# Attention phase: layer-norm statistics double-buffered and shortened, prologue splitting moved from Pool to ScalarE and VectorE, K rounding and O evacuation re-timed in the steady loop

A Trainium2 kernel in raw Bass, reviewed for correctness before it was run.

## The reference

~~~python
import numpy as np
import jax
import jax.numpy as jnp
def _softmax(x, axis=-1):
    return jax.nn.softmax(x, axis=axis)
def _gelu(x):
    return jax.nn.gelu(x, approximate=True)
def _silu(x):
    return jax.nn.silu(x)
def _sigmoid(x):
    return jax.nn.sigmoid(x)
def _layernorm(x, axis=-1, eps=1e-05):
    m = jnp.mean(x, axis=axis, keepdims=True)
    v = jnp.var(x, axis=axis, keepdims=True)
    return (x - m) / jnp.sqrt(v + eps)
def _scatter_add(tgt, idx, src, axis=0):
    return tgt.at[idx].add(src)
def _segment_sum(src, seg, n):
    return jax.ops.segment_sum(src, seg, n)
kernel_name = 'mk_xattn_ffn_d1_seqx_r4_3314e6'
def setup_inputs(seed: int=0):
    np.random.seed(seed)
    _w = jnp.asarray
    def _rec_inputs():
        import jax
        import jax.numpy as jnp
        _rk = jax.random.key(seed)
        x = -0.0005207 + 1.001 * jax.random.normal(jax.random.fold_in(_rk, 1), (4, 512, 256), jnp.float32)
        _lenS = 512 - jax.random.randint(jax.random.fold_in(_rk, 7), (4,), 0, max(1, 512 // 4) + 1, jnp.int32)
        _lenS2 = 1024 - jax.random.randint(jax.random.fold_in(_rk, 8), (4,), 0, max(1, 1024 // 4) + 1, jnp.int32)
        _ctx_1024P = jax.random.normal(jax.random.fold_in(_rk, 11), (4, 16, 256), jnp.float32)
        _ctx_1024c = jax.random.dirichlet(jax.random.fold_in(_rk, 511), 0.3 * jnp.ones((16,), jnp.float32), (4, 1024))
        _ctx_1024t = jnp.einsum('bsk,bkd->bsd', _ctx_1024c, _ctx_1024P)
        _ctx_1024t = _ctx_1024t * jax.lax.rsqrt(jnp.mean(jnp.square(_ctx_1024t)) + 1e-12) * 0.953939
        ctx_1024 = -1.52775e-05 + 0.999936 * (_ctx_1024t + 0.3 * jax.random.normal(jax.random.fold_in(_rk, 611), (4, 1024, 256), jnp.float32))
        return (x, ctx_1024)
    x, ctx_1024 = _rec_inputs()
    def _L0_xattn_setup():
        import jax, jax.numpy as jnp
        import numpy as np
        DIM = 256
        HEADS = 16
        DHEAD = 64
        INNER = HEADS * DHEAD
        EPS = 1e-05
        def layer_norm(x, g, b):
            mu = jnp.mean(x, axis=-1, keepdims=True)
            var = jnp.mean(jnp.square(x - mu), axis=-1, keepdims=True)
            return (x - mu) * jax.lax.rsqrt(var + EPS) * g + b
        def apply_rope(x, cos, sin):
            d2 = x.shape[-1] // 2
            x1, x2 = (x[..., :d2], x[..., d2:])
            return jnp.concatenate([x1 * cos - x2 * sin, x2 * cos + x1 * sin], axis=-1)
        key = jax.random.key(seed)
        ks = jax.random.split(key, 10)
        B, N, S = (8, 64, 1024)
        latents = jax.random.normal(ks[0], (B, N, DIM), dtype=jnp.float32)
        context = jax.random.normal(ks[1], (B, S, DIM), dtype=jnp.float32)
        cos = jax.random.uniform(ks[2], (S, DHEAD // 2), dtype=jnp.float32)
        sin = jax.random.uniform(ks[3], (S, DHEAD // 2), dtype=jnp.float32)
        init = lambda k, shp, fan_in: jax.random.normal(k, shp, dtype=jnp.float32) / np.sqrt(fan_in)
        return {'latents': latents, 'context': context, 'cos': cos, 'sin': sin, 'ln_lat_g': jnp.ones((DIM,), jnp.float32), 'ln_lat_b': jnp.zeros((DIM,), jnp.float32), 'ln_ctx_g': jnp.ones((DIM,), jnp.float32), 'ln_ctx_b': jnp.zeros((DIM,), jnp.float32), 'Wq': init(ks[4], (DIM, INNER), DIM), 'Wkv': init(ks[5], (DIM, 2 * INNER), DIM), 'Wo': init(ks[6], (INNER, DIM), INNER), 'bo': jnp.zeros((DIM,), jnp.float32)}
    _L0_xattn_all = _L0_xattn_setup()
    _L0_xattn_in = {k: v for k, v in _L0_xattn_all.items() if k in ('cos', 'sin', 'ln_lat_g', 'ln_lat_b', 'ln_ctx_g', 'ln_ctx_b', 'Wq', 'Wkv', 'Wo', 'bo')}
    del _L0_xattn_all
    def _L0_ffn_setup():
        import jax, jax.numpy as jnp
        import numpy as np
        B, S, D = (4, 1024, 256)
        E, H = (16, 128)
        key = jax.random.key(seed)
        k0, k1, k2, k3 = jax.random.split(key, 4)
        std = 1.0 / np.sqrt(D)
        input_tensor = jax.random.normal(k0, (B, S, D), dtype=jnp.float32)
        expert_sel = jax.random.normal(k1, (E, D), dtype=jnp.float32) * std
        keys = jax.random.normal(k2, (E, D, H), dtype=jnp.float32) * std
        values = jax.random.normal(k3, (E, H, D), dtype=jnp.float32) * (1.0 / np.sqrt(E * H))
        return {'input_tensor': input_tensor, 'expert_sel': expert_sel, 'keys': keys, 'values': values}
    _L0_ffn_all = _L0_ffn_setup()
    _L0_ffn_in = {k: v for k, v in _L0_ffn_all.items() if k in ('expert_sel', 'keys', 'values')}
    del _L0_ffn_all
    return {'x': x, 'ctx_1024': ctx_1024, 'L0_xattn_cos': _L0_xattn_in['cos'], 'L0_xattn_sin': _L0_xattn_in['sin'], 'L0_xattn_ln_lat_g': _L0_xattn_in['ln_lat_g'], 'L0_xattn_ln_lat_b': _L0_xattn_in['ln_lat_b'], 'L0_xattn_ln_ctx_g': _L0_xattn_in['ln_ctx_g'], 'L0_xattn_ln_ctx_b': _L0_xattn_in['ln_ctx_b'], 'L0_xattn_Wq': _L0_xattn_in['Wq'], 'L0_xattn_Wkv': _L0_xattn_in['Wkv'], 'L0_xattn_Wo': _L0_xattn_in['Wo'], 'L0_xattn_bo': _L0_xattn_in['bo'], 'L0_ffn_expert_sel': _L0_ffn_in['expert_sel'], 'L0_ffn_keys': _L0_ffn_in['keys'], 'L0_ffn_values': _L0_ffn_in['values']}
def reference(x, ctx_1024, L0_xattn_cos, L0_xattn_sin, L0_xattn_ln_lat_g, L0_xattn_ln_lat_b, L0_xattn_ln_ctx_g, L0_xattn_ln_ctx_b, L0_xattn_Wq, L0_xattn_Wkv, L0_xattn_Wo, L0_xattn_bo, L0_ffn_expert_sel, L0_ffn_keys, L0_ffn_values):
    import jax
    import jax.numpy as jnp
    def _L0_xattn_ref(latents, context, cos, sin, ln_lat_g, ln_lat_b, ln_ctx_g, ln_ctx_b, Wq, Wkv, Wo, bo):
        import jax, jax.numpy as jnp
        import numpy as np
        DIM = 256
        HEADS = 16
        DHEAD = 64
        INNER = HEADS * DHEAD
        EPS = 1e-05
        def layer_norm(x, g, b):
            mu = jnp.mean(x, axis=-1, keepdims=True)
            var = jnp.mean(jnp.square(x - mu), axis=-1, keepdims=True)
            return (x - mu) * jax.lax.rsqrt(var + EPS) * g + b
        def apply_rope(x, cos, sin):
            d2 = x.shape[-1] // 2
            x1, x2 = (x[..., :d2], x[..., d2:])
            return jnp.concatenate([x1 * cos - x2 * sin, x2 * cos + x1 * sin], axis=-1)
        b, n, _ = latents.shape
        s = context.shape[1]
        lat = layer_norm(latents, ln_lat_g, ln_lat_b)
        ctx = layer_norm(context, ln_ctx_g, ln_ctx_b)
        q = (lat @ Wq).reshape(b, n, HEADS, DHEAD).transpose(0, 2, 1, 3)
        kv = ctx @ Wkv
        k, v = jnp.split(kv, 2, axis=-1)
        k = k.reshape(b, s, HEADS, DHEAD).transpose(0, 2, 1, 3)
        v = v.reshape(b, s, HEADS, DHEAD).transpose(0, 2, 1, 3)
        k = apply_rope(k, cos[None, None], sin[None, None])
        scale = DHEAD ** (-0.5)
        attn = jnp.einsum('bhnd,bhsd->bhns', q, k) * scale
        attn = jnp.clip(attn, -11.0, 11.0)
        attn = jax.nn.softmax(attn, axis=-1)
        out = jnp.einsum('bhns,bhsd->bhnd', attn, v)
        out = out.transpose(0, 2, 1, 3).reshape(b, n, INNER)
        return out @ Wo + bo
    def _L0_ffn_ref(input_tensor, expert_sel, keys, values):
        import jax, jax.numpy as jnp
        import numpy as np
        B, S, D = (4, 1024, 256)
        E, H = (16, 128)
        sel = jax.nn.sigmoid(jnp.einsum('bsd,ed->bse', input_tensor, expert_sel))
        scores = jax.nn.relu(jnp.einsum('bsd,edh->bseh', input_tensor, keys))
        out = jnp.einsum('bseh,ehv,bse->bsv', scores, values, sel)
        return out
    x = x + _L0_xattn_ref(_layernorm(x, axis=-1), ctx_1024, L0_xattn_cos, L0_xattn_sin, L0_xattn_ln_lat_g, L0_xattn_ln_lat_b, L0_xattn_ln_ctx_g, L0_xattn_ln_ctx_b, L0_xattn_Wq, L0_xattn_Wkv, L0_xattn_Wo, L0_xattn_bo)
    x = x + _L0_ffn_ref(_layernorm(x, axis=-1), L0_ffn_expert_sel, L0_ffn_keys, L0_ffn_values)
    return x
_drawn_inputs = setup_inputs
def setup_inputs(seed=0):
    import zlib
    import numpy as np
    out = dict(_drawn_inputs(seed))
    spreads = {'L0_xattn_ln_lat_g': (1.0, 0.6),
     'L0_xattn_ln_lat_b': (0.0, 0.648),
     'L0_xattn_ln_ctx_g': (1.0, 0.2),
     'L0_xattn_ln_ctx_b': (0.0, 0.1),
     'L0_xattn_bo': (0.0, 0.1)}
    factors = {'L0_xattn_cos': 5.676, 'L0_xattn_sin': 5.661}
    for name, (base, spread) in spreads.items():
        noise = np.random.default_rng([zlib.crc32(name.encode()), seed]).standard_normal(out[name].shape)
        drawn = base * np.exp(spread * noise) if base else spread * noise
        out[name] = jnp.asarray(drawn.astype(out[name].dtype))
    for name, factor in factors.items():
        out[name] = (out[name] * factor).astype(out[name].dtype)
    return out
~~~

## The kernel before

This version passed the check below.

Parts that the change does not touch are left out, as marked.

~~~python
from contextlib import ExitStack
import concourse.bass as bass
from concourse import mybir
F32 = mybir.dt.float32
F32R = mybir.dt.float32r
ALU = mybir.AluOpType
ACT = mybir.ActivationFunctionType
P = 128
DMA = 16
B, NQ, D = 4, 512, 256
S = 1024
HEADS, DH = 16, 64
INNER = HEADS * DH
KT = D // P
PAIRS = HEADS // 2
NPAIR = B * PAIRS
STEPS = 8
ALL = B * NQ
EXPERTS, HID = 16, 128
CHUNKS = ALL // 512
EPS = 1e-5
CLIP_HI = 59874.141715197816
CLIP_LO = 1.670170079024566e-05
FIRST_TILES = 9
LAG = 2
POOL_STEPS = (2, 4, 6)
DVE_STEPS = (0, 1, 3, 5, 7)
# ... lines 28 to 33 left out
def attention_phase(nc, x, ctx_in, cosT, sinT, cols, Wq, Wkv, Wo, yT):
    with ExitStack() as st:
        def sb(name, shape, dt=F32):
            return st.enter_context(nc.sbuf_tensor(name, shape, dt))
        def psum(name, shape):
            return st.enter_context(nc.psum_tensor(name, shape, F32))
        def sem(name):
            return st.enter_context(nc.semaphore(name))
        ident = sb("ident", [P, P])
        cos_sb = sb("cos_sb", [P, S])
        sin_sb = sb("sin_sb", [P, S])
        col_sb = sb("col_sb", [P, 10])
        ctx_raw = [sb(f"ctx_raw{i}", [P, D]) for i in range(2)]
        x_raw = [sb(f"x_raw{i}", [64, D]) for i in range(2)]
        bn_c = sb("bn_c", [P, 6])
        bn_x = sb("bn_x", [64, 6])
        mv_c = sb("mv_c", [P, 2])
        mv_x = sb("mv_x", [64, 2])
        rstd_c = sb("rstd_c", [P, 2])
        rx = sb("rx", [64, 7])
        power = sb("power", [P, 1])
        eps = sb("eps", [P, 1])
        carry_pool = sb("carry_pool", [P, 1])
        carry_dve = sb("carry_dve", [P, 1])
        ctx_n = sb("ctx_n", [P, D])
        x_n = sb("x_n", [64, D])
        ctx_t32 = sb("ctx_t32", [P, KT, P])
        x_t32 = sb("x_t32", [P, KT, 64])
        ctxT_hi = sb("ctxT_hi", [P, 2, KT, S], F32R)
        ctxT_lo = sb("ctxT_lo", [P, 2, KT, S], F32R)
        xT_hi = sb("xT_hi", [P, 2, KT, NQ], F32R)
        xT_lo = sb("xT_lo", [P, 2, KT, NQ], F32R)
        WC = 3 * KT * P + D
        w_raw = sb("w_raw", [P, WC])
        w_hi = [sb(f"w_hi{i}", [P, WC], F32R) for i in range(2)]
        w_lo = [sb(f"w_lo{i}", [P, WC], F32R) for i in range(2)]
        k32 = sb("k32", [P, S])
        k_swap = sb("k_swap", [P, S])
        k_stack = [[sb(f"k_stack{i}{h}", [P, S], F32R) for h in range(2)] for i in range(2)]
        q_hi = sb("q_hi", [P, NQ], F32R)
        q_lo = sb("q_lo", [P, NQ], F32R)
# ... lines 75 to 90 left out
        ident_zero = sem("ident_zero")
        ident_ready = sem("ident_ready")
        sin_signed = sem("sin_signed")
        y_zeroed = sem("y_zeroed")
        y_biased = sem("y_biased")
        ones_ready = sem("ones_ready")
        tile_loaded = [sem(f"tile_loaded{i}") for i in range(2)]
        bn_done = sem("bn_done")
        stats_ready = sem("stats_ready")
        rstd_step = sem("rstd_step")
        power_ready = sem("power_ready")
        rstd_ready = sem("rstd_ready")
        normed = sem("normed")
        turned = sem("turned")
        affine_done = sem("affine_done")
        tile_hi = sem("tile_hi")
        tile_split = sem("tile_split")
        w_loaded = sem("w_loaded")
        w_hi_done = sem("w_hi_done")
        w_split = sem("w_split")
        k_projected = sem("k_projected")
        k_evac = sem("k_evac")
        k_swapped = sem("k_swapped")
        k_times = sem("k_times")
        k_roped = sem("k_roped")
        k_hi_done = sem("k_hi_done")
        k_split = sem("k_split")
        q_projected = sem("q_projected")
# ... lines 119 to 155 left out
        def _(sp):
            def load_tile(t):
                slot = t % 2 if isinstance(t, int) else t_slot[0]
                tt = t % (B * STEPS)
                sp.dma_start(ctx_raw[slot][:], ctx_in[bass.ds(tt * P, P), :]).then_inc(tile_loaded[slot], DMA)
                sp.dma_start(x_raw[slot][:], x[bass.ds(tt * 64, 64), :]).then_inc(tile_loaded[slot], DMA)
            t_slot = [0]
            def load_weights(w, has_wo=True):
                wait(sp, w_split, w)
                p = w % PAIRS
                for which, src, off in ((0, Wq, 0), (1, Wkv, 0), (2, Wkv, INNER)):
                    at = which * KT * P
                    sp.dma_start(
                        w_raw[:, at:at + KT * P].rearrange("c (k n) -> c k n", k=KT),
                        src[:, bass.ds(p * P + off, P)].rearrange("(k c) n -> c k n", k=KT),
                    ).then_inc(w_loaded, DMA)
                pw = (w + PAIRS - 2) % PAIRS
                sp.dma_start(w_raw[:, 3 * KT * P:], Wo[bass.ds(pw * P, P), :]).then_inc(w_loaded, DMA)
            def swap_k(p):
                wait(sp, k_evac, 2 * p + 2)
                wait(sp, k_roped, p)
                for q in range(4):
                    a, b = 32 * q, 32 * (q ^ 1)
                    sp.dma_start(k_swap[a:a + 32, :], k32[b:b + 32, :]).then_inc(k_swapped, DMA)
            def stack_q(p, h):
                wait(sp, scores_ready, STEPS * (p - 1) + 4 * (h + 1))
                src = slice(DH * h, DH * h + DH)
                for half in range(2):
# ... lines 184 to 188 left out
            for q in range(4):
                rows = slice(32 * q, 32 * q + 32)
                sp.dma_start(cos_sb[rows, :], cosT).then_inc(consts_loaded, DMA)
                sp.dma_start(sin_sb[rows, :], sinT).then_inc(consts_loaded, DMA)
            sp.dma_start(col_sb[:], cols).then_inc(consts_loaded, DMA)
            load_tile(1)
            load_weights(1)
            for t in range(2, FIRST_TILES + 1):
                sp.wait_ge(normed, 2 * (t - 1))
                load_tile(t)
            load_weights(2)
# ... lines 200 to 202 left out
            stack_q(0, 1)
            def iteration(n, par, project, prep):
                if project:
                    swap_k(n + 1)
# ... lines 207 to 217 left out
                iteration(2 * m, 0, True, True)
                iteration(2 * m + 1, 1, True, True)
            iteration(NPAIR - 2, 0, True, False)
        @block.gpsimd
        def _(pool):
            pool.memset(ident[:], 0.0).then_inc(ident_zero, 1)
            pool.wait_ge(ident_zero, 1)
            pool.affine_select(out=ident[:], in_=ident[:], compare_op=ALU.not_equal, fill=1.0, base=0,
                               pattern=[[-1, P]], channel_multiplier=1).then_inc(ident_ready, 1)
            def rstd(t):
                wait(pool, stats_ready, 2 * t + 2)
                wait(pool, normed, 2 * t)
                pool.tensor_tensor(rstd_c[:, 0:1], mv_c[:, 1:2], eps[:], ALU.add).then_inc(rstd_step, 1)
                pool.tensor_tensor(rx[:, 0:1], mv_x[:, 1:2], eps[0:64, :], ALU.add).then_inc(rstd_step, 1)
                pool.wait_ge(rstd_step, 7 * t + 1)
                pool.tensor_tensor(rstd_c[:, 1:2], rstd_c[:, 0:1], power[:], ALU.pow).then_inc(rstd_ready, 1)
                pool.wait_ge(rstd_step, 7 * t + 2)
                pool.tensor_tensor(rx[:, 1:2], rx[:, 0:1], power[0:64, :], ALU.pow).then_inc(rstd_step, 1)
                pool.wait_ge(rstd_step, 7 * t + 3)
                pool.tensor_tensor(rx[:, 2:3], rx[:, 1:2], rx[:, 1:2], ALU.mult).then_inc(rstd_step, 1)
                pool.wait_ge(rstd_step, 7 * t + 4)
                pool.tensor_tensor(rx[:, 3:4], rx[:, 2:3], mv_x[:, 1:2], ALU.mult).then_inc(rstd_step, 1)
                pool.wait_ge(rstd_step, 7 * t + 5)
                pool.tensor_tensor(rx[:, 4:5], rx[:, 3:4], eps[0:64, :], ALU.add).then_inc(rstd_step, 1)
                pool.wait_ge(rstd_step, 7 * t + 6)
                pool.tensor_tensor(rx[:, 5:6], rx[:, 4:5], power[0:64, :], ALU.pow).then_inc(rstd_step, 1)
                pool.wait_ge(rstd_step, 7 * t + 7)
                pool.tensor_tensor(rx[:, 6:7], rx[:, 5:6], rx[:, 1:2], ALU.mult).then_inc(rstd_ready, 1)
            def split_tile(t):
                wait(pool, affine_done, 4 * t + 4)
                bp = (t // STEPS) % 2
                cs = t % STEPS
                c_hi = ctxT_hi[:, bass.ds(bp, 1), :, bass.ds(cs * P, P)]
                c_lo = ctxT_lo[:, bass.ds(bp, 1), :, bass.ds(cs * P, P)]
                x_hi = xT_hi[:, bass.ds(bp, 1), :, bass.ds(cs * 64, 64)]
                x_lo = xT_lo[:, bass.ds(bp, 1), :, bass.ds(cs * 64, 64)]
                c32 = ctx_t32[:, :, :].rearrange("p (a k) n -> p a k n", a=1)
                x32 = x_t32[:, :, :].rearrange("p (a k) n -> p a k n", a=1)
                pool.tensor_copy(c_hi, c32).then_inc(tile_hi, 1)
                pool.tensor_copy(x_hi, x32).then_inc(tile_hi, 1)
                pool.wait_ge(tile_hi, 2 * t + 2)
                pool.tensor_tensor(c_lo, c32, c_hi, ALU.subtract).then_inc(tile_split, 1)
                pool.tensor_tensor(x_lo, x32, x_hi, ALU.subtract).then_inc(tile_split, 1)
            def round_weights(w, par):
                wait(pool, w_loaded, 4 * DMA * (w + 1))
                wait(pool, v_projected, 2 * (w - 1))
                wait(pool, y_projected, 2 * (w - 3))
                pool.tensor_tensor(carry_pool[:], eps[:], power[:], ALU.add)
                pool.tensor_copy(w_hi[par][:], w_raw[:]).then_inc(w_hi_done, 1)
            def split_weights(w, par):
                pool.wait_ge(w_hi_done, w + 1)
                pool.tensor_tensor(w_lo[par][:], w_raw[:], w_hi[par][:], ALU.subtract).then_inc(w_split, 1)
            pool.memset(power[:], -0.5).then_inc(power_ready, 1)
            pool.memset(eps[:], EPS).then_inc(power_ready, 1)
            pool.wait_ge(power_ready, 2)
            rstd(0)
            round_weights(0, 0)
            split_weights(0, 0)
            rstd(1)
            split_tile(0)
            for t in range(2, FIRST_TILES):
                rstd(t)
                split_tile(t - 1)
            split_tile(FIRST_TILES - 1)
            round_weights(1, 1)
            split_weights(1, 1)
            pool.memset(yT[:, :, :], 0.0).then_inc(y_zeroed, 1)
            for v, fill in ((v_hi, 1.0), (v_lo, 0.0)):
                for i in range(2):
                    middle = raw(v[i]).rearrange("p (t a d) -> p t a d", a=3, d=DH)[:, :, 1, :]
                    pool.memset(middle, fill).then_inc(ones_ready, 1)
            def split_probs(n, s):
                wait(pool, p_hi_done, STEPS * n + s + 1)
                pool.tensor_tensor(p_lo[s % 2][:], probs[s % 2][:], p_hi[s % 2][:],
                                   ALU.subtract).then_inc(p_split_pool, 1)
            def iteration(n, par, project, prep):
                if prep:
                    rstd(n + FIRST_TILES)
                split_probs(n, 2)
                round_weights(n + 2, par)
                split_probs(n, 4)
                split_weights(n + 2, par)
                if prep:
                    split_tile(n + FIRST_TILES)
                split_probs(n, 6)
            iteration(0, 0, True, True)
            iteration(1, 1, True, True)
# ... lines 305 to 310 left out
        def _(pe):
# ... lines 312 to 325 left out
            def turn_tile(t):
                wait(pe, normed, 2 * t + 2)
                for k in range(KT):
                    pe.transpose(job_ps[1][:, k * P:(k + 1) * P], ctx_n[:, k * P:(k + 1) * P], ident[:])
# ... lines 330 to 333 left out
            def project_k(p, par, half):
                wait(pe, tile_split, 2 * (p + STEPS))
                wait(pe, w_split, p + 1)
                wait(pe, y_added, 2 * (p - 2) - 1 + half)
                wait(pe, v_split, 2 * p - 1 + half)
# ... lines 339 to 357 left out
            def project_y(n, par, bank_user):
                wait(pe, o_split, n + 1)
                wait(pe, w_split, n + 3)
                for mt in range(2):
                    if bank_user is not None:
# ... lines 363 to 396 left out
            for t in range(FIRST_TILES):
                wait(pe, affine_done, 4 * t)
                turn_tile(t)
            project_k(0, 0, 0)
            wait(pe, affine_done, 4 * FIRST_TILES)
            project_k(0, 0, 1)
            project_q(0, 0)
# ... lines 404 to 406 left out
            turn_v(0, 1)
            def iteration(n, par, project, prep, first=False):
                nxt = 1 - par
                for s in range(STEPS):
                    scores(n, s, par)
                    if project:
# ... lines 413 to 421 left out
                        if s == 4:
                            if prep:
                                wait(pe, affine_done, 4 * (n + FIRST_TILES) + 4)
                            project_v(n + 1, nxt, 1)
                        if s in (5, 6):
# ... lines 427 to 445 left out
        def _(act):
            def affine(t):
                wait(act, turned, t + 1)
                wait(act, tile_split, 2 * t)
                for k in range(KT):
                    act.activation(ctx_t32[:, k, :], job_ps[1][:, k * P:(k + 1) * P], ACT.Identity,
                                   bias=b_ctx[:, k:k + 1], scale=g_ctx[:, k:k + 1]).then_inc(affine_done, 1)
                for k in range(KT):
                    act.activation(x_t32[:, k, :], job_ps[1][:, 256 + 64 * k:320 + 64 * k], ACT.Identity,
                                   bias=b_lat[:, k:k + 1], scale=g_lat[:, k:k + 1]).then_inc(affine_done, 1)
            def evac_k(p, half):
                wait(act, k_projected, 2 * p + 1 + half)
                wait(act, k_split, 2 * p)
                act.copy(k32[:, half * 512:(half + 1) * 512], job_ps[half][:]).then_inc(k_evac, 1)
            def round_q(p):
                wait(act, q_projected, p + 1)
                for h in range(2):
                    wait(act, q_stacked[h], 4 * DMA * p)
                act.copy(q_hi[:], job_ps[0][:]).then_inc(q_hi_done, 1)
            def evac_v(p, half):
                wait(act, v_projected, 2 * p + 1 + half)
                wait(act, v_turned, 2 * p)
                act.copy(vT32[:, half * 512:(half + 1) * 512], job_ps[half][:]).then_inc(v_evac, 1)
            def round_v(p, par, half):
                wait(act, v_turned, 2 * p + 1 + half)
                wait(act, pv_done, STEPS * (p - 1))
                act.copy(v_part(v_hi[par], slice(4 * half, 4 * half + 4)),
                         job_ps[half][:].rearrange("p (t a d) -> p t a d", t=4, a=2)).then_inc(v_hi_done, 1)
            def round_k(p, par):
                wait(act, k_roped, p + 1)
                wait(act, scores_ready, STEPS * (p - 1))
                for h in range(2):
                    rows = slice(DH * h, DH * h + DH)
                    act.copy(k_stack[par][h][rows, :], k32[rows, :]).then_inc(k_hi_done, 1)
            def exp(n, s):
                g = STEPS * n + s
                wait(act, scores_ready, g + 1)
                wait_split(act, n, s - 2)
                act.activation(probs[s % 2][:], score_ps[s % 2][:], ACT.Exp, scale=DH ** -0.5).then_inc(exp_done, 1)
            def round_probs(n, s):
                g = STEPS * n + s
                wait(act, clipped, g + 1)
                wait(act, pv_done, g - 1)
                act.copy(p_hi[s % 2][:], probs[s % 2][:]).then_inc(p_hi_done, 1)
            def evac_o(n, h):
                wait(act, pv_done, STEPS * n + 4 * h + 4)
                wait(act, o_split, n)
                dst = slice(DH * h, DH * h + DH)
                other = slice(DH * (1 - h), DH * (1 - h) + DH)
                act.copy(o_raw[dst, :], o_ps[h][dst, :]).then_inc(o_evac[h], 1)
                act.copy(den[dst, :], o_ps[h][other, :]).then_inc(o_evac[h], 1)
            act.wait_ge(consts_loaded, 9 * DMA)
            for t in range(FIRST_TILES):
                affine(t)
            evac_k(0, 0)
            evac_k(0, 1)
            round_q(0)
            evac_v(0, 0)
            evac_v(0, 1)
            round_v(0, 0, 0)
            round_v(0, 0, 1)
            round_k(0, 0)
            def iteration(n, par, project, prep, first=False):
                for s in range(STEPS):
                    exp(n, s)
                    if project:
                        if s < 2:
                            evac_k(n + 1, s)
                        if s == 2:
                            round_q(n + 1)
                        if s == 3:
                            if prep:
                                affine(n + FIRST_TILES)
                            evac_v(n + 1, 0)
                        if s == 4:
                            evac_v(n + 1, 1)
                        if s in (5, 6):
                            round_v(n + 1, 1 - par, s - 5)
                        if s == 6:
                            round_k(n + 1, 1 - par)
                    if s == 2 and not first:
                        evac_o(n - 1, 1)
                    if s == 6:
                        evac_o(n, 0)
                    round_probs(n, s)
            iteration(0, 0, True, True, first=True)
            iteration(1, 1, True, True)
            with act.Fori(1, NPAIR // 2 - 1) as m:
                iteration(2 * m, 0, True, True)
                iteration(2 * m + 1, 1, True, True)
            iteration(NPAIR - 2, 0, True, False)
            iteration(NPAIR - 1, 1, False, False)
            evac_o(NPAIR - 1, 1)
        @block.vector
        def _(dve):
            def stats(t, slot):
                wait(dve, tile_loaded[slot], 2 * DMA * (t // 2 + 1))
                wait(dve, normed, 2 * t)
                dve.bn_stats(bn_c[:], ctx_raw[slot][:]).then_inc(bn_done, 1)
                dve.bn_stats(bn_x[:], x_raw[slot][:]).then_inc(bn_done, 1)
                dve.wait_ge(bn_done, 2 * t + 2)
                dve.tensor_copy(carry_dve[:], bn_c[:, 0:1])
                dve.bn_aggr(mv_c[:], bn_c[:]).then_inc(stats_ready, 1)
                dve.bn_aggr(mv_x[:], bn_x[:]).then_inc(stats_ready, 1)
            def normalize(t, slot):
                wait(dve, stats_ready, 2 * t + 2)
                wait(dve, rstd_ready, 2 * t + 2)
                wait(dve, turned, t)
                dve.tensor_scalar(ctx_n[:], ctx_raw[slot][:], mv_c[:, 0:1], rstd_c[:, 1:2],
                                  ALU.subtract, ALU.mult).then_inc(normed, 1)
                dve.tensor_scalar(x_n[:], x_raw[slot][:], mv_x[:, 0:1], rx[:, 6:7],
                                  ALU.subtract, ALU.mult).then_inc(normed, 1)
            def split_q(p):
                wait(dve, q_hi_done, p + 1)
                for h in range(2):
                    wait(dve, q_stacked[h], 4 * DMA * p)
                dve.tensor_tensor(q_lo[:], job_ps[0][:], q_hi[:], ALU.subtract).then_inc(q_split, 1)
            def rope_times(p):
                wait(dve, k_evac, 2 * p + 2)
                wait(dve, k_swapped, 4 * DMA * (p + 1))
                dve.tensor_tensor(k32[:], k32[:], cos_sb[:], ALU.mult).then_inc(k_times, 1)
                dve.tensor_tensor(k_swap[:], k_swap[:], sin_sb[:], ALU.mult).then_inc(k_times, 1)
            def rope_add(p):
                wait(dve, k_times, 2 * p + 2)
                dve.tensor_tensor(k32[:], k32[:], k_swap[:], ALU.add).then_inc(k_roped, 1)
            def split_k(p, par):
                for h in range(2):
                    wait(dve, k_hi_done, 2 * p + 1 + h)
                    rows = slice(DH * h, DH * h + DH)
                    other = slice(DH * (1 - h), DH * (1 - h) + DH)
                    dve.tensor_tensor(k_stack[par][h][other, :], k32[rows, :], k_stack[par][h][rows, :],
                                      ALU.subtract).then_inc(k_split, 1)
            def split_v(p, par, half):
                wait(dve, v_hi_done, 2 * p + 1 + half)
                tiles = slice(4 * half, 4 * half + 4)
                dve.tensor_tensor(v_part(v_lo[par], tiles), job_ps[half][:].rearrange("p (t a d) -> p t a d", t=4, a=2),
                                  v_part(v_hi[par], tiles), ALU.subtract).then_inc(v_split, 1)
            def split_probs(n, s):
                wait(dve, p_hi_done, STEPS * n + s + 1)
                dve.tensor_tensor(p_lo[s % 2][:], probs[s % 2][:], p_hi[s % 2][:],
                                  ALU.subtract).then_inc(p_split_dve, 1)
            def clip(n, s):
                g = STEPS * n + s
# ... lines 589 to 591 left out
            def invert(n, half):
# ... lines 593 to 595 left out
                dve.reciprocal(part, part).then_inc(den_inv, 1)
            def split_o(n):
                wait(dve, den_inv, 2 * n + 2)
                dve.tensor_tensor(o_raw[:], o_raw[:], den[:], ALU.mult).then_inc(o_scaled, 1)
                wait(dve, o_scaled, n + 1)
                wait(dve, y_projected, 2 * n)
                dve.tensor_copy(o_hi[:], o_raw[:]).then_inc(o_hi_done, 1)
                wait(dve, o_hi_done, n + 1)
                dve.tensor_tensor(o_lo[:], o_raw[:], o_hi[:], ALU.subtract).then_inc(o_split, 1)
            def add_y(n, part):
                for mt in range(2):
                    wait(dve, y_projected, 2 * n + 1 + mt)
                    wait(dve, y_added, 2 * n - 1 + mt)
                    acc = yT[:, mt, bass.ds((n // PAIRS) * NQ, NQ)]
                    dve.tensor_tensor(acc, job_ps[mt][:], acc, ALU.add).then_inc(y_added, 1)
            for t in range(FIRST_TILES):
                stats(t, t % 2)
                normalize(t, t % 2)
            dve.wait_ge(consts_loaded, 9 * DMA)
            for q in (0, 2):
                rows = slice(32 * q, 32 * q + 32)
                dve.tensor_scalar(sin_sb[rows, :], sin_sb[rows, :], -1.0, None, ALU.mult).then_inc(sin_signed, 1)
            dve.wait_ge(sin_signed, 2)
            split_q(0)
            rope_times(0)
            rope_add(0)
            split_v(0, 0, 0)
            split_v(0, 0, 1)
            split_k(0, 0)
            dve.wait_ge(y_zeroed, 1)
            for mt in range(2):
                dve.tensor_scalar(yT[:, mt, :], yT[:, mt, :], bo[:, mt:mt + 1], None, ALU.add).then_inc(y_biased, 1)
            dve.wait_ge(y_biased, 2)
            def iteration(n, par, project, prep, first=False):
                for s in range(STEPS):
                    clip(n, s)
                    if s == 0 and prep:
                        stats(n + FIRST_TILES, 1 - par)
                    if s == 1 and prep:
                        normalize(n + FIRST_TILES, 1 - par)
                    if s == 2 and project:
                        split_q(n + 1)
                    if s in (2, 3) and not first:
                        invert(n - 1, s - 2)
                    if s == 4 and project:
                        rope_times(n + 1)
                    if s == 5:
                        if project:
                            rope_add(n + 1)
                        if not first:
                            split_o(n - 1)
                    if s in (5, 6) and project:
                        split_v(n + 1, 1 - par, s - 5)
                    if s == 7:
                        if project:
                            split_k(n + 1, 1 - par)
                        if not first:
                            add_y(n - 1, par)
                    if s in DVE_STEPS:
                        split_probs(n, s)
            iteration(0, 0, True, True, first=True)
            iteration(1, 1, True, True)
            with dve.Fori(1, NPAIR // 2 - 1) as m:
                iteration(2 * m, 0, True, True)
                iteration(2 * m + 1, 1, True, True)
            iteration(NPAIR - 2, 0, True, False)
            iteration(NPAIR - 1, 1, False, False)
            invert(NPAIR - 1, 0)
            invert(NPAIR - 1, 1)
            split_o(NPAIR - 1)
            add_y(NPAIR - 1, 1)
def ffn_phase(nc, x, selT, keys, values, sel_dram, out, yT):
    with ExitStack() as st:
        def sb(name, shape, dt=F32):
            return st.enter_context(nc.sbuf_tensor(name, shape, dt))
        def psum(name, shape):
            return st.enter_context(nc.psum_tensor(name, shape, F32))
        def sem(name):
            return st.enter_context(nc.semaphore(name))
        TILES = ALL // P
        PER = TILES // CHUNKS
        ARING = 4
        FLAG = 3
        GROUP = 4
        GROUPS = EXPERTS // GROUP
# ... lines 681 to 746 left out
        def _(sp):
# ... lines 748 to 753 left out
            for lot in range(4):
                wait(sp, w_split, lot)
                if lot < 2:
                    sp.dma_start(w_raw[:].rearrange("p (e h) -> p e h", h=HID),
# ... lines 758 to 765 left out
            sp.wait_ge(stored, DMA * CHUNKS)
            def load_gates(c, q, slot):
                wait(sp, gated, GROUP * (GROUPS * c + q - 1))
                src = sel_dram[bass.ds(c, 1), GROUP * q:GROUP * q + GROUP, :].rearrange("a e n -> a (e n)")
                sp.dma_start(sel_all[slot][:], src[0, :].partition_broadcast(P)).then_inc(sel_loaded[slot], DMA)
            def store(c):
                for i in range(2):
# ... lines 773 to 776 left out
            load_gates(0, 1, 1)
            def chunk(c, first=False, last=False):
                load_gates(c, 2, 0)
                load_gates(c, 3, 1)
# ... lines 781 to 792 left out
        def _(pool):
            pool.memset(ident[:], 0.0).then_inc(ident_zero, 1)
            pool.wait_ge(ident_zero, 1)
            pool.affine_select(out=ident[:], in_=ident[:], compare_op=ALU.not_equal, fill=1.0, base=0,
                               pattern=[[-1, P]], channel_multiplier=1).then_inc(ident_ready, 1)
            pool.memset(power[:], -0.5).then_inc(power_ready, 1)
            pool.wait_ge(power_ready, 1)
            for t in range(TILES):
                pool.wait_ge(stats_ready, t + 1)
                wait(pool, normed, t - 1)
                pool.tensor_scalar(rstd[t % 2][:, 0:1], mv[t % 2][:, 1:2], EPS, None, ALU.add).then_inc(eps_added, 1)
                pool.wait_ge(eps_added, t + 1)
                pool.tensor_tensor(rstd[t % 2][:, 1:2], rstd[t % 2][:, 0:1], power[:], ALU.pow).then_inc(rstd_ready, 1)
            def split_act(g, e):
                wait(pool, act_hi_done, g + 1)
                pool.tensor_tensor(act_lo[e % ARING][:], act32[e % ARING][:], act_hi[e % ARING][:],
                                   ALU.subtract).then_inc(act_split, 1)
            with pool.Fori(0, CHUNKS) as c:
                for e in range(EXPERTS):
                    split_act(EXPERTS * c + e, e)
        @block.tensor
        def _(pe):
# ... lines 815 to 823 left out
            def turn_x(t):
                pe.wait_ge(normed, t + 1)
                wait(pe, x_split, t - 1)
                for k in range(KT):
# ... lines 828 to 849 left out
            pe.wait_ge(gate_exp, CHUNKS)
            pe.wait_ge(w_split, 4)
            def expert_in(c, g, e):
                wait(pe, gated, g - ARING + 1)
# ... lines 854 to 878 left out
            pe.wait_ge(fin_added, TILES)
            def chunk(c, first=False):
                for e in range(EXPERTS):
                    g = EXPERTS * c + e
# ... lines 883 to 896 left out
        def _(act):
            def round_x(t):
                act.wait_ge(x_turned, t + 1)
                dst = xT_hi[:, :, t * P:(t + 1) * P]
                act.copy(dst, h_ps[t % 2][:, 0:KT * P].rearrange("p (k n) -> p k n", k=KT)).then_inc(x_hi_done, 1)
            def exp_gate(c):
                act.wait_ge(logits_ready, c + 1)
                act.activation(gate[c][:], h_ps[2 + c % 2][0:EXPERTS, :], ACT.Exp, scale=-1.0).then_inc(gate_exp, 1)
            def round_weights(lot):
                act.wait_ge(raw_loaded, DMA * (lot + 1))
                act.copy(lots[lot][0], w_raw[:]).then_inc(w_hi_done, 1)
            for t in range(TILES):
                round_x(t)
# ... lines 910 to 916 left out
            def round_act(g, e):
                act.wait_ge(gated, g + 1)
                wait(act, summed, g - ARING + 1)
                act.copy(act_hi[e % ARING][:], act32[e % ARING][:]).then_inc(act_hi_done, 1)
            def evac_out(c):
                act.wait_ge(summed, EXPERTS * (c + 1))
                for mt in range(2):
                    act.copy(outT[:, mt, :], out_ps[mt][:]).then_inc(out_evac, 1)
            def chunk(c, first=False):
                for e in range(EXPERTS):
                    if e == FLAG and not first:
# ... lines 928 to 934 left out
        def _(dve):
            def residual(t):
                dve.wait_ge(y_turned, t + 1)
                if t % 4 == 0:
                    dve.wait_ge(x_loaded, DMA * 4)
                dve.tensor_tensor(x2[:, t, :], fin_ps[t % 2][:, 0, :], x2[:, t, :], ALU.add).then_inc(fin_added, 1)
                dve.wait_ge(fin_added, t + 1)
                wait(dve, stats_ready, t)
                dve.bn_stats(bn[:], x2[:, t, :]).then_inc(bn_done, 1)
                dve.wait_ge(bn_done, t + 1)
                dve.bn_aggr(mv[t % 2][:], bn[:]).then_inc(stats_ready, 1)
            def normalize(t):
                dve.wait_ge(rstd_ready, t + 1)
                wait(dve, x_turned, t - 1)
                dve.tensor_scalar(x_n[t % 2][:], x2[:, t, :], mv[t % 2][:, 0:1], rstd[t % 2][:, 1:2],
                                  ALU.subtract, ALU.mult).then_inc(normed, 1)
            def split_x(t):
                dve.wait_ge(x_hi_done, t + 1)
                dve.tensor_tensor(xT_lo[:, :, t * P:(t + 1) * P],
                                  h_ps[t % 2][:, 0:KT * P].rearrange("p (k n) -> p k n", k=KT),
                                  xT_hi[:, :, t * P:(t + 1) * P], ALU.subtract).then_inc(x_split, 1)
            def split_weights(lot):
                dve.wait_ge(w_hi_done, lot + 1)
                dve.tensor_tensor(lots[lot][1], w_raw[:], lots[lot][0], ALU.subtract).then_inc(w_split, 1)
            def invert_gate(c):
                dve.wait_ge(gate_exp, c + 1)
                dve.tensor_scalar(gate[c][:], gate[c][:], 1.0, None, ALU.add).then_inc(gate_plus, 1)
                dve.wait_ge(gate_plus, c + 1)
                dve.reciprocal(gate[c][:], gate[c][:]).then_inc(gate_ready, 1)
# ... lines 964 to 969 left out
            dve.tensor_tensor(sel_lo[:, :, 0:EXPERTS], sel_w[:], sel_hi[:, :, 0:EXPERTS],
                              ALU.subtract).then_inc(sel_split, 2)
            residual(0)
            for t in range(TILES):
# ... lines 974 to 999 left out
            def add_out(c):
                for i in range(2):
                    dve.wait_ge(out_turned, 2 * c + i + 1)
                    dve.wait_ge(stored, DMA * (CHUNKS + 2 * c))
                    dve.tensor_tensor(x_out[i][:], fin_ps[i][:], x2[:, bass.ds(c * PER + 2 * i, 2), :],
                                      ALU.add).then_inc(fin_added, 1)
            def chunk(c, first=False):
                for e in range(EXPERTS):
                    gate_h(c, e)
# ... lines 1009 to 1014 left out
def build(nc, x, ctx_in, cosT, sinT, cols, Wq, Wkv, Wo, selT, keys, values, out, sel_dram):
    with ExitStack() as st:
        yT = st.enter_context(nc.sbuf_tensor("yT", [P, 2, ALL], F32))
        attention_phase(nc, x, ctx_in, cosT, sinT, cols, Wq, Wkv, Wo, yT)
        ffn_phase(nc, x, selT, keys, values, sel_dram, out, yT)
def kernel(x, ctx_1024, L0_xattn_cos, L0_xattn_sin, L0_xattn_ln_lat_g, L0_xattn_ln_lat_b, L0_xattn_ln_ctx_g,
# ... lines 1021 to 1042 left out
    ins = [nc.dram_tensor(name, a.shape, mybir.dt.from_np(a.dtype), kind="ExternalInput").ap()
           for name, a in arrays.items()]
    out = nc.dram_tensor("out", (ALL, D), F32, kind="ExternalOutput").ap()
    sel_dram = nc.dram_tensor("sel_dram", (CHUNKS, EXPERTS, 512), F32, kind="Internal").ap()
# ... lines 1047 to 1050 left out
~~~

## The change

The change shortens the serial chain behind each tile's reciprocal standard deviation. VectorE now prepares both variances, folding the latents' two layer norms into `v*(1+EPS)+EPS*EPS`, and Pool takes one `pow` over a [P, 2] pair. Statistics get two slots, so tile t+1 can be measured before tile t is normalised. In the prologue the tile and weight splits leave Pool for VectorE and ScalarE, and in the loop `rope_add`, `round_k` and `split_k` run earlier while `evac_o(n, 0)` runs one step later.

~~~diff
--- before.py
+++ after.py
@@ -46,15 +46,14 @@
         ctx_raw = [sb(f"ctx_raw{i}", [P, D]) for i in range(2)]
         x_raw = [sb(f"x_raw{i}", [64, D]) for i in range(2)]
         bn_c = sb("bn_c", [P, 6])
         bn_x = sb("bn_x", [64, 6])
-        mv_c = sb("mv_c", [P, 2])
-        mv_x = sb("mv_x", [64, 2])
-        rstd_c = sb("rstd_c", [P, 2])
-        rx = sb("rx", [64, 7])
-        power = sb("power", [P, 1])
-        eps = sb("eps", [P, 1])
-        carry_pool = sb("carry_pool", [P, 1])
+        mv_c = [sb(f"mv_c{i}", [P, 2]) for i in range(2)]
+        mv_x = [sb(f"mv_x{i}", [64, 2]) for i in range(2)]
+        var_sb = [sb(f"var_sb{i}", [P, 2]) for i in range(2)]
+        rstd_sb = [sb(f"rstd_sb{i}", [P, 2]) for i in range(2)]
+        power = sb("power", [P, 2])
+        carry_pool = sb("carry_pool", [P, 2])
         carry_dve = sb("carry_dve", [P, 1])
         ctx_n = sb("ctx_n", [P, D])
         x_n = sb("x_n", [64, D])
         ctx_t32 = sb("ctx_t32", [P, KT, P])
@@ -96,9 +95,9 @@
         ones_ready = sem("ones_ready")
         tile_loaded = [sem(f"tile_loaded{i}") for i in range(2)]
         bn_done = sem("bn_done")
         stats_ready = sem("stats_ready")
-        rstd_step = sem("rstd_step")
+        aggregated = sem("aggregated")
         power_ready = sem("power_ready")
         rstd_ready = sem("rstd_ready")
         normed = sem("normed")
         turned = sem("turned")
@@ -223,27 +222,12 @@
             pool.memset(ident[:], 0.0).then_inc(ident_zero, 1)
             pool.wait_ge(ident_zero, 1)
             pool.affine_select(out=ident[:], in_=ident[:], compare_op=ALU.not_equal, fill=1.0, base=0,
                                pattern=[[-1, P]], channel_multiplier=1).then_inc(ident_ready, 1)
-            def rstd(t):
+            def rstd(t, slot):
                 wait(pool, stats_ready, 2 * t + 2)
-                wait(pool, normed, 2 * t)
-                pool.tensor_tensor(rstd_c[:, 0:1], mv_c[:, 1:2], eps[:], ALU.add).then_inc(rstd_step, 1)
-                pool.tensor_tensor(rx[:, 0:1], mv_x[:, 1:2], eps[0:64, :], ALU.add).then_inc(rstd_step, 1)
-                pool.wait_ge(rstd_step, 7 * t + 1)
-                pool.tensor_tensor(rstd_c[:, 1:2], rstd_c[:, 0:1], power[:], ALU.pow).then_inc(rstd_ready, 1)
-                pool.wait_ge(rstd_step, 7 * t + 2)
-                pool.tensor_tensor(rx[:, 1:2], rx[:, 0:1], power[0:64, :], ALU.pow).then_inc(rstd_step, 1)
-                pool.wait_ge(rstd_step, 7 * t + 3)
-                pool.tensor_tensor(rx[:, 2:3], rx[:, 1:2], rx[:, 1:2], ALU.mult).then_inc(rstd_step, 1)
-                pool.wait_ge(rstd_step, 7 * t + 4)
-                pool.tensor_tensor(rx[:, 3:4], rx[:, 2:3], mv_x[:, 1:2], ALU.mult).then_inc(rstd_step, 1)
-                pool.wait_ge(rstd_step, 7 * t + 5)
-                pool.tensor_tensor(rx[:, 4:5], rx[:, 3:4], eps[0:64, :], ALU.add).then_inc(rstd_step, 1)
-                pool.wait_ge(rstd_step, 7 * t + 6)
-                pool.tensor_tensor(rx[:, 5:6], rx[:, 4:5], power[0:64, :], ALU.pow).then_inc(rstd_step, 1)
-                pool.wait_ge(rstd_step, 7 * t + 7)
-                pool.tensor_tensor(rx[:, 6:7], rx[:, 5:6], rx[:, 1:2], ALU.mult).then_inc(rstd_ready, 1)
+                wait(pool, normed, 2 * (t - 1))
+                pool.tensor_tensor(rstd_sb[slot][:], var_sb[slot][:], power[:], ALU.pow).then_inc(rstd_ready, 1)
             def split_tile(t):
                 wait(pool, affine_done, 4 * t + 4)
                 bp = (t // STEPS) % 2
                 cs = t % STEPS
@@ -261,27 +245,19 @@
             def round_weights(w, par):
                 wait(pool, w_loaded, 4 * DMA * (w + 1))
                 wait(pool, v_projected, 2 * (w - 1))
                 wait(pool, y_projected, 2 * (w - 3))
-                pool.tensor_tensor(carry_pool[:], eps[:], power[:], ALU.add)
+                pool.tensor_tensor(carry_pool[:], power[:], power[:], ALU.add)
                 pool.tensor_copy(w_hi[par][:], w_raw[:]).then_inc(w_hi_done, 1)
             def split_weights(w, par):
                 pool.wait_ge(w_hi_done, w + 1)
                 pool.tensor_tensor(w_lo[par][:], w_raw[:], w_hi[par][:], ALU.subtract).then_inc(w_split, 1)
+            for slot in range(2):
+                pool.memset(var_sb[slot][:], 1.0).then_inc(power_ready, 1)
             pool.memset(power[:], -0.5).then_inc(power_ready, 1)
-            pool.memset(eps[:], EPS).then_inc(power_ready, 1)
-            pool.wait_ge(power_ready, 2)
-            rstd(0)
-            round_weights(0, 0)
-            split_weights(0, 0)
-            rstd(1)
-            split_tile(0)
-            for t in range(2, FIRST_TILES):
-                rstd(t)
-                split_tile(t - 1)
-            split_tile(FIRST_TILES - 1)
-            round_weights(1, 1)
-            split_weights(1, 1)
+            pool.wait_ge(power_ready, 3)
+            for t in range(FIRST_TILES):
+                rstd(t, t % 2)
             pool.memset(yT[:, :, :], 0.0).then_inc(y_zeroed, 1)
             for v, fill in ((v_hi, 1.0), (v_lo, 0.0)):
                 for i in range(2):
                     middle = raw(v[i]).rearrange("p (t a d) -> p t a d", a=3, d=DH)[:, :, 1, :]
@@ -291,9 +267,9 @@
                 pool.tensor_tensor(p_lo[s % 2][:], probs[s % 2][:], p_hi[s % 2][:],
                                    ALU.subtract).then_inc(p_split_pool, 1)
             def iteration(n, par, project, prep):
                 if prep:
-                    rstd(n + FIRST_TILES)
+                    rstd(n + FIRST_TILES, 1 - par)
                 split_probs(n, 2)
                 round_weights(n + 2, par)
                 split_probs(n, 4)
                 split_weights(n + 2, par)
@@ -470,14 +446,13 @@
                 wait(act, v_turned, 2 * p + 1 + half)
                 wait(act, pv_done, STEPS * (p - 1))
                 act.copy(v_part(v_hi[par], slice(4 * half, 4 * half + 4)),
                          job_ps[half][:].rearrange("p (t a d) -> p t a d", t=4, a=2)).then_inc(v_hi_done, 1)
-            def round_k(p, par):
+            def round_k(p, par, h):
                 wait(act, k_roped, p + 1)
                 wait(act, scores_ready, STEPS * (p - 1))
-                for h in range(2):
-                    rows = slice(DH * h, DH * h + DH)
-                    act.copy(k_stack[par][h][rows, :], k32[rows, :]).then_inc(k_hi_done, 1)
+                rows = slice(DH * h, DH * h + DH)
+                act.copy(k_stack[par][h][rows, :], k32[rows, :]).then_inc(k_hi_done, 1)
             def exp(n, s):
                 g = STEPS * n + s
                 wait(act, scores_ready, g + 1)
                 wait_split(act, n, s - 2)
@@ -493,19 +468,26 @@
                 dst = slice(DH * h, DH * h + DH)
                 other = slice(DH * (1 - h), DH * (1 - h) + DH)
                 act.copy(o_raw[dst, :], o_ps[h][dst, :]).then_inc(o_evac[h], 1)
                 act.copy(den[dst, :], o_ps[h][other, :]).then_inc(o_evac[h], 1)
+            def round_weights(w, par):
+                act.wait_ge(w_loaded, 4 * DMA * (w + 1))
+                act.copy(w_hi[par][:], w_raw[:]).then_inc(w_hi_done, 1)
+            round_weights(0, 0)
             act.wait_ge(consts_loaded, 9 * DMA)
             for t in range(FIRST_TILES):
                 affine(t)
+                if t == 1:
+                    round_weights(1, 1)
             evac_k(0, 0)
             evac_k(0, 1)
             round_q(0)
             evac_v(0, 0)
             evac_v(0, 1)
             round_v(0, 0, 0)
             round_v(0, 0, 1)
-            round_k(0, 0)
+            round_k(0, 0, 0)
+            round_k(0, 0, 1)
             def iteration(n, par, project, prep, first=False):
                 for s in range(STEPS):
                     exp(n, s)
                     if project:
@@ -520,13 +502,12 @@
                         if s == 4:
                             evac_v(n + 1, 1)
                         if s in (5, 6):
                             round_v(n + 1, 1 - par, s - 5)
-                        if s == 6:
-                            round_k(n + 1, 1 - par)
+                            round_k(n + 1, 1 - par, s - 5)
                     if s == 2 and not first:
                         evac_o(n - 1, 1)
-                    if s == 6:
+                    if s == 7:
                         evac_o(n, 0)
                     round_probs(n, s)
             iteration(0, 0, True, True, first=True)
             iteration(1, 1, True, True)
@@ -539,23 +520,40 @@
         @block.vector
         def _(dve):
             def stats(t, slot):
                 wait(dve, tile_loaded[slot], 2 * DMA * (t // 2 + 1))
-                wait(dve, normed, 2 * t)
+                wait(dve, aggregated, 2 * t)
                 dve.bn_stats(bn_c[:], ctx_raw[slot][:]).then_inc(bn_done, 1)
                 dve.bn_stats(bn_x[:], x_raw[slot][:]).then_inc(bn_done, 1)
                 dve.wait_ge(bn_done, 2 * t + 2)
                 dve.tensor_copy(carry_dve[:], bn_c[:, 0:1])
-                dve.bn_aggr(mv_c[:], bn_c[:]).then_inc(stats_ready, 1)
-                dve.bn_aggr(mv_x[:], bn_x[:]).then_inc(stats_ready, 1)
+                dve.bn_aggr(mv_c[slot][:], bn_c[:]).then_inc(aggregated, 1)
+                dve.bn_aggr(mv_x[slot][:], bn_x[:]).then_inc(aggregated, 1)
+                dve.wait_ge(aggregated, 2 * t + 2)
+                dve.tensor_scalar(var_sb[slot][:, 0:1], mv_c[slot][:, 1:2], EPS, None, ALU.add).then_inc(stats_ready, 1)
+                dve.tensor_scalar(var_sb[slot][0:64, 1:2], mv_x[slot][:, 1:2], 1.0 + EPS, EPS * EPS,
+                                  ALU.mult, ALU.add).then_inc(stats_ready, 1)
             def normalize(t, slot):
-                wait(dve, stats_ready, 2 * t + 2)
-                wait(dve, rstd_ready, 2 * t + 2)
+                wait(dve, rstd_ready, t + 1)
                 wait(dve, turned, t)
-                dve.tensor_scalar(ctx_n[:], ctx_raw[slot][:], mv_c[:, 0:1], rstd_c[:, 1:2],
+                dve.tensor_scalar(ctx_n[:], ctx_raw[slot][:], mv_c[slot][:, 0:1], rstd_sb[slot][:, 0:1],
                                   ALU.subtract, ALU.mult).then_inc(normed, 1)
-                dve.tensor_scalar(x_n[:], x_raw[slot][:], mv_x[:, 0:1], rx[:, 6:7],
+                dve.tensor_scalar(x_n[:], x_raw[slot][:], mv_x[slot][:, 0:1], rstd_sb[slot][0:64, 1:2],
                                   ALU.subtract, ALU.mult).then_inc(normed, 1)
+            def split_tile(t):
+                dve.wait_ge(affine_done, 4 * t + 4)
+                bp, cs = t // STEPS, t % STEPS
+                c_at, x_at = slice(cs * P, cs * P + P), slice(cs * 64, cs * 64 + 64)
+                dve.tensor_copy(ctxT_hi[:, bp, :, c_at], ctx_t32[:]).then_inc(tile_hi, 1)
+                dve.tensor_copy(xT_hi[:, bp, :, x_at], x_t32[:]).then_inc(tile_hi, 1)
+                dve.wait_ge(tile_hi, 2 * t + 2)
+                dve.tensor_tensor(ctxT_lo[:, bp, :, c_at], ctx_t32[:], ctxT_hi[:, bp, :, c_at],
+                                  ALU.subtract).then_inc(tile_split, 1)
+                dve.tensor_tensor(xT_lo[:, bp, :, x_at], x_t32[:], xT_hi[:, bp, :, x_at],
+                                  ALU.subtract).then_inc(tile_split, 1)
+            def split_weights(w, par):
+                dve.wait_ge(w_hi_done, w + 1)
+                dve.tensor_tensor(w_lo[par][:], w_raw[:], w_hi[par][:], ALU.subtract).then_inc(w_split, 1)
             def split_q(p):
                 wait(dve, q_hi_done, p + 1)
                 for h in range(2):
                     wait(dve, q_stacked[h], 4 * DMA * p)
@@ -607,11 +605,19 @@
                     wait(dve, y_projected, 2 * n + 1 + mt)
                     wait(dve, y_added, 2 * n - 1 + mt)
                     acc = yT[:, mt, bass.ds((n // PAIRS) * NQ, NQ)]
                     dve.tensor_tensor(acc, job_ps[mt][:], acc, ALU.add).then_inc(y_added, 1)
+            stats(0, 0)
+            split_weights(0, 0)
             for t in range(FIRST_TILES):
-                stats(t, t % 2)
+                if t + 1 < FIRST_TILES:
+                    stats(t + 1, (t + 1) % 2)
                 normalize(t, t % 2)
+                if t == 3:
+                    split_weights(1, 1)
+                if t:
+                    split_tile(t - 1)
+            split_tile(FIRST_TILES - 1)
             dve.wait_ge(consts_loaded, 9 * DMA)
             for q in (0, 2):
                 rows = slice(32 * q, 32 * q + 32)
                 dve.tensor_scalar(sin_sb[rows, :], sin_sb[rows, :], -1.0, None, ALU.mult).then_inc(sin_signed, 1)
@@ -638,20 +644,18 @@
                     if s in (2, 3) and not first:
                         invert(n - 1, s - 2)
                     if s == 4 and project:
                         rope_times(n + 1)
-                    if s == 5:
-                        if project:
-                            rope_add(n + 1)
-                        if not first:
-                            split_o(n - 1)
+                    if s == 4 and project:
+                        rope_add(n + 1)
+                    if s == 5 and not first:
+                        split_o(n - 1)
                     if s in (5, 6) and project:
                         split_v(n + 1, 1 - par, s - 5)
-                    if s == 7:
-                        if project:
-                            split_k(n + 1, 1 - par)
-                        if not first:
-                            add_y(n - 1, par)
+                    if s == 6 and project:
+                        split_k(n + 1, 1 - par)
+                    if s == 7 and not first:
+                        add_y(n - 1, par)
                     if s in DVE_STEPS:
                         split_probs(n, s)
             iteration(0, 0, True, True, first=True)
             iteration(1, 1, True, True)
~~~

## The check

The check is the build for the chip, then a run in the instruction-level simulator with its race detector on. The run must end, and the outputs must be finite and agree with the reference within bounds. The ways it can end:

A. it passes
B. a data race: two accesses to the same memory (SBUF, PSUM or DRAM) that nothing orders, a PSUM bank conflict among them
C. a semaphore race: a wait that different increments can meet, or an increment or clear that is not ordered with a wait and can change what the wait sees
D. deadlock or hang: instructions wait on each other for ever, whether the build finds the cycle, the simulator stops, or the run times out
E. NaN or inf turns up in an output or on the way
F. wrong values: finite, but they differ from the reference by more than the check allows
G. a read of memory that was never written or still holds another tile's data, or an access out of bounds
H. the build refuses the kernel: no space, an operand or instruction that the hardware rules do not allow, or a check of the builder such as low-precision accumulation
I. the chip stops the program with an error

## The review, before the run

**1. `var_sb` initialisation (least trusted).** Pool now fills a buffer that another engine also writes: `pool.memset(var_sb[slot][:], 1.0).then_inc(power_ready, 1)`. The fill is needed because `bn_x` covers 64 rows, so rows 64–127 of column 1 would otherwise be unwritten when the [P, 2] `pow` reads them.

The memset covers all of [P, 2]. That includes column 0 and rows 0–63 of column 1, which VectorE writes in `stats` with `dve.tensor_scalar(var_sb[slot][:, 0:1], ...)` and `dve.tensor_scalar(var_sb[slot][0:64, 1:2], ...)`.

The only wait on `power_ready` is Pool's own `pool.wait_ge(power_ready, 3)`. The edges reaching VectorE before its first write are as follows.
- `stats(0, 0)` waits on `tile_loaded[0]`, which comes from an SP DMA. The visible SP code before it waits on nothing from Pool, and the few lines left out have little room for such a wait.
- `wait(dve, aggregated, 0)` is empty. `bn_done` and `aggregated >= 2` are VectorE's own increments.

So nothing orders the Pool memset of `var_sb[0]` before VectorE's write.

Slot 1 is the same. Between the two, `split_weights(0, 0)` waits on `w_hi_done`, which ScalarE raises after `w_loaded`. `stats(1, 1)` waits on `tile_loaded[1]`. The first Pool-to-VectorE edge is `rstd_ready >= 1` in `normalize(0)`, and `stats(1)` runs before that.

By time the memset very probably lands first, because the DMA takes about 2 µs. Values would then be right, but this is an unordered write-write pair on the same bytes. In the previous version Pool alone touched `power` and `eps`, so no such edge was needed.

**2. Other reuse of the statistics buffers.** These are safe.
- `mv_c[slot]`: overwritten at t, last read by `normalize(t-2)`. In the prologue the tile-t load waits `normed >= 2*(t-1)`, and `tile_loaded` carries that; in the loop the load waits on `q_split`, which VectorE raises after that `normalize`.
- `var_sb[slot]` after the first use: `normalize(t-2)` waited `rstd_ready >= t-1` before `stats(t)`.
- `rstd_sb[slot]`: Pool waits `normed >= 2*(t-1)`.
- `bn_c`, `bn_x`: guarded by `aggregated >= 2*t`.
- Slots: tile n+9 uses `1 - par`, which equals (n+9)%2.

**3. Counts and deadlock in the prologue.** ScalarE rounds weights 0, VectorE splits them, and `w_split = 1` lets SP load weights 1 before tile 2. ScalarE rounds weights 1 after `affine(1)`. VectorE wants `w_hi_done >= 2` only at t = 3. `split_tile(t-1)` needs `affine_done >= 4t`, which `turned >= t` and `tile_split >= 2(t-1)` allow. Nine tiles give `tile_split = 18`. No cycle.

**4. Semaphores now raised by two engines.** These are ordered.
- `tile_hi`, `tile_split`: Pool's first split (t = 9) waits `affine_done >= 40`, behind `affine(9)`, which waits `tile_split >= 18`.
- `w_hi_done`, `w_split`: Pool's w = 2 waits `w_loaded >= 192`, and that load waits `w_split >= 2`.

**5. Loop re-timing.** `round_k` at s = 5 and 6 waits on `k_roped`, raised by VectorE at s = 4. `split_k` at s = 6 follows ScalarE's `round_k(.., 1)`, which precedes only `round_probs(n, 6)`. `k_stack` reuse is held by `scores_ready >= 8(p-1)`. `evac_o(n, 0)` at s = 7 needs `o_split >= n`, raised at s = 5, and the next writer of `o_ps[0]` comes in the next iteration. No cycle and no new PSUM pairing.

**6. Numerics and build.** (v+eps)·(v/(v+eps)+eps) = v(1+eps)+eps², so one `pow` gives the combined factor. The new SBUF tensors add a few dozen bytes per partition. The fp32r destinations use operations already used for `q_hi` and `o_hi`. Shapes of the VectorE tile split agree: [P, KT, 128] and [P, KT, 64].

Chances: A 11, B 78, C 3, D 3, E 1, F 1, G 1, H 2, I 0.

Forecast: B.

## The result

The version failed with a data race.

~~~text
RaceCondition: Single-core race (core 0)
WRITE(var_sb0) without proper synchronization with prior op WRITE(var_sb0) which is Pool instruction #8, but this WRITE is only synchronized with Pool instructions through #4.
Prior Instruction I-349 :  PL Memset out=[dt.float32@var_sb0_set:[[2, 128], [1, 2]]] mode=Const constant=1065353216  update:S[power_ready]++1
Current Instruction I-2640 : DVE TensorScalarPtr wait:S[aggregated]>=2 out=[dt.float32@var_sb0_set:[[2, 128], [1, 1]]] in=[dt.float32@mv_c0_set+1:[[2, 128], [1, 1]], 0.00001] op0=AluOpType.add reverse0=False op1=AluOpType.bypass reverse1=False apply_transpose=False is_tensor_scalar_addr=False is_scalar_tensor_tensor=False is_tensor_tensor_scan=False negate_second_output=False  update:S[stats_ready]++1
~~~

## The repair

A later version passed the same check. Against the failing version:

~~~diff
--- before.py
+++ after.py
@@ -600,18 +600,19 @@
                 dve.tensor_copy(o_hi[:], o_raw[:]).then_inc(o_hi_done, 1)
                 wait(dve, o_hi_done, n + 1)
                 dve.tensor_tensor(o_lo[:], o_raw[:], o_hi[:], ALU.subtract).then_inc(o_split, 1)
             def add_y(n, part):
                 for mt in range(2):
                     wait(dve, y_projected, 2 * n + 1 + mt)
                     wait(dve, y_added, 2 * n - 1 + mt)
                     acc = yT[:, mt, bass.ds((n // PAIRS) * NQ, NQ)]
                     dve.tensor_tensor(acc, job_ps[mt][:], acc, ALU.add).then_inc(y_added, 1)
+            dve.wait_ge(power_ready, 3)
             stats(0, 0)
             split_weights(0, 0)
             for t in range(FIRST_TILES):
                 if t + 1 < FIRST_TILES:
                     stats(t + 1, (t + 1) % 2)
                 normalize(t, t % 2)
                 if t == 3:
                     split_weights(1, 1)
                 if t:
~~~

## Why

The change gives `var_sb` two writers on different engines and orders neither one's first write against the other's. On Pool, `pool.memset(var_sb[slot][:], 1.0).then_inc(power_ready, 1)` fills the whole [128, 2] tile of each slot. On VectorE, `stats` writes column 0 with `dve.tensor_scalar(var_sb[slot][:, 0:1], mv_c[slot][:, 1:2], EPS, None, ALU.add)`, and rows 0–63 of column 1 with the instruction after it.

The message names the first such pair. I-349 is the Pool memset of `var_sb0`: constant 1065353216 is the bit pattern of 1.0, and it updates `power_ready`. I-2640 is the VectorE add of 0.00001, which waits for `aggregated` >= 2. Since the wait is written as `2 * t + 2`, the value 2 means t = 0, so this is the write in `stats(0, 0)`.

What VectorE has waited for by then comes to this:
- `wait(dve, tile_loaded[slot], 2 * DMA * (t // 2 + 1))` waits for DMAs that SP issues.
- `wait(dve, aggregated, 2 * t)` is at zero for t = 0.
- `bn_done` and `aggregated` >= 2 are raised by VectorE itself.

None of these follows the memset. In the code shown, the only wait on this phase's `power_ready` is `pool.wait_ge(power_ready, 3)`, which directly holds Pool alone. VectorE's first edge that follows the memsets is `wait(dve, rstd_ready, t + 1)` in `normalize(0, 0)`, and both `stats(0, 0)` and `stats(1, 1)` come before it. Hence the tool's finding: the memset is Pool instruction #8, and VectorE is ordered only behind Pool through #4.

Slot 1 has the same gap by the code, and so does column 1. The tool reported one pair only, so those are read from the source.

The version before could not have this fault. There Pool alone wrote and read `power` and `eps`, and `mv_c` was written by VectorE alone. The new fill is needed because the [P, 2] `pow` reads rows 64–127 of column 1, which `bn_x` with its 64 rows never supplies.

The repair is a single added line, `dve.wait_ge(power_ready, 3)`, in front of `stats(0, 0)`. In this phase the code shows three increments of `power_ready`: one for each slot's memset and one for `power`. The value 3 is therefore reached only when both fills are complete. VectorE runs its stream in order, so every later write to `var_sb` in either slot follows the fills.

This is a cure and not a silencing: it adds the missing order between the very two writes. It adds no cycle, since Pool's memsets wait only on Pool's own `ident_zero`. The other lines of that diff are context.

The repaired version passed, so the rest of the change, with its prologue split and its re-timed K rounding and O evacuation, holds under this check. The evidence does not settle which edge carries the order through Pool #4.

## On a chip

The order is missing on a chip too: the Trainium skill, page "Trainium Architecture — The Big Picture", says the engines run independently and that unsynchronised access to the same memory is a real hazard. If the memset landed after the VectorE write, the variance would become 1.0 and Pool's `pow` would give 1.0 as that tile's scale, a silent wrong value. Nothing shown says how often, if ever, the timing would fall that way.

## The review in hindsight

The review was right, and named this pair as its least trusted place. The deciding step was to list every wait that VectorE passes before its first write to `var_sb`, to find "The only wait on `power_ready` is Pool's own", and to note that `rstd_ready` comes only in `normalize(0)`, after `stats(1, 1)`.

One side remark was weaker. "By time the memset very probably lands first" set the DMA's roughly 2 µs against nothing. Pool has a memset, a wait and an `affine_select` in front of the fills, and their cost was never added up. The forecast did not rest on that remark.

## What to carry to other kernels

When a buffer gains a start-up fill on one engine while another engine writes the real data, look for a wait on the fill's semaphore in the second engine's stream, ahead of its first write. A wait on the filling engine does not by itself hold the other engine. When statistics or loads are moved one trip ahead, check which cross-engine edge used to come first: here two calls of `stats` run before the first edge from Pool that follows the fills.
